# A change to a kernel

A Trainium2 kernel in raw Bass. Each change is traced through the code before it is run; then its result is given, and at the end why.

## The inputs

From the reference program:

~~~python
kernel_name = 'mk_seq_postln_d1_jaxref_r4_feef26'
_drawn_inputs = setup_inputs
def setup_inputs(seed: int=0):
    np.random.seed(seed)
    _w = jnp.asarray
    def _L0_attn_setup():
        import jax, jax.numpy as jnp
        import numpy as np
        B, N, C = (8, 1024, 256)
        key = jax.random.key(seed)
        k1, k2, k3 = jax.random.split(key, 3)
        x = jax.random.normal(k1, (B, N, C), dtype=jnp.float32)
        w_qkv = jax.random.normal(k2, (3 * C, C), dtype=jnp.float32) * C ** (-0.5)
        w_conv1 = jax.random.normal(k3, (C,), dtype=jnp.float32) * C ** (-0.5)
        return {'x': x, 'w_qkv': w_qkv, 'w_conv1': w_conv1}
    _L0_attn_in = _L0_attn_setup()
    def _L0_ffn_setup():
        import jax, jax.numpy as jnp
        import numpy as np
        D = 256
        H = 192
        E = 8
        K = 2
        NS = 2
        ROUTE_SCALE = 1.0
        def _gated_mlp(x, w1, w2):
            h = x @ w1.T
            y, g = jnp.split(h, 2, axis=-1)
            return y * jax.nn.silu(g) @ w2.T
        key = jax.random.key(seed)
        ks = jax.random.split(key, 6)
        s = 0.02
        return {'x': jax.random.normal(ks[0], (2, 256, D), jnp.float32), 'gate_w': jax.random.normal(ks[1], (E, D), jnp.float32) * s, 'W1': jax.random.normal(ks[2], (E, 2 * H, D), jnp.float32) * s, 'W2': jax.random.normal(ks[3], (E, D, H), jnp.float32) * s, 'Ws1': jax.random.normal(ks[4], (2 * NS * H, D), jnp.float32) * s, 'Ws2': jax.random.normal(ks[5], (D, NS * H), jnp.float32) * s}
    _L0_ffn_in = _L0_ffn_setup()
    _d = {'L0_attn_x': _L0_attn_in['x'], 'L0_attn_w_qkv': _L0_attn_in['w_qkv'], 'L0_attn_w_conv1': _L0_attn_in['w_conv1'], 'L0_ffn_gate_w': _L0_ffn_in['gate_w'], 'L0_ffn_W1': _L0_ffn_in['W1'], 'L0_ffn_W2': _L0_ffn_in['W2'], 'L0_ffn_Ws1': _L0_ffn_in['Ws1'], 'L0_ffn_Ws2': _L0_ffn_in['Ws2']}
    _x0 = _d['L0_attn_x']
    _d['L0_attn_x'] = jax.random.normal(jax.random.fold_in(jax.random.key(seed), 1), (2, 2048, 256), dtype=_x0.dtype)
    del _x0
    return _d
def setup_inputs(seed=0):
    import zlib
    import numpy as np
    out = dict(_drawn_inputs(seed))
    spreads = {}
    factors = {'L0_ffn_gate_w': 8.0,
     'L0_ffn_W1': 8.0,
     'L0_ffn_W2': 8.0,
     'L0_ffn_Ws1': 2.875,
     'L0_ffn_Ws2': 2.794}
    for name, (base, spread) in spreads.items():
        noise = np.random.default_rng([zlib.crc32(name.encode()), seed]).standard_normal(out[name].shape)
        drawn = base * np.exp(spread * noise) if base else spread * noise
        out[name] = jnp.asarray(drawn.astype(out[name].dtype))
    for name, factor in factors.items():
        out[name] = (out[name] * factor).astype(out[name].dtype)
    return out
~~~

## The kernel

This version passes the check below. Parts that the changes do not touch are left out, as marked.

~~~python
from contextlib import ExitStack
import numpy as np
import concourse.bass as bass
import concourse.mybir as mybir
F32 = mybir.dt.float32
F32R = mybir.dt.float32r
I32 = mybir.dt.int32
BF16 = mybir.dt.bfloat16
ALU = mybir.AluOpType
ACT = mybir.ActivationFunctionType
AX = mybir.AxisListType
RMAX = bass.bass_isa.ReduceOp.max
RADD = bass.bass_isa.ReduceOp.add
P = 128
B, N, C = 2, 2048, 256
TB = N // P
NT = B * TB
KC = C // P
E, K, H = 8, 2, 192
F = 2 * H
HS = 384
MC = HS // P
G = 4
GT = G * P
NG = NT // G
NP = NG // 2
EPS = 1e-5
NEAREST = 1.5 * 2.0 ** 23
SCALE = float(C) ** -0.5
CAP = B * N + P
BLOCKS = (K * B * N + E * (P - 1)) // P
NBK = -(-BLOCKS // 4) * 4
PAIRS = NBK // 2
IDLE = NBK - K * B * N // P
ROWS = E * CAP + IDLE * P
CX = C + 2 + E
# ... lines 37 to 40 left out
FULL = 16
# ... lines 42 to 48 stand in the diff
def closed_pairs(groups):
    return -(-((K * int(groups * GT) + E * (P - 1)) // P) // 2)
def width(j):
    return 2 if 2 * j + 1 < BLOCKS else 1
def results_signalled(pairs):
    return pairs + sum(width(j) - 1 for j in range(BY_BLOCK, pairs))
# ... lines 55 to 58 left out
def post_norm_layer(nc, x, w_qkv, w_kv_t, w_conv, gate_t, w1_t, w2_t, ws1_t, ws2_t, out):
    rows_in = nc.dram_tensor("rows_in", [ROWS, CX], F32, kind="Internal").ap()
    rows_out = nc.dram_tensor("rows_out", [OUTS, C], F32, kind="Internal").ap()
    with ExitStack() as ctx:
        def sb(name, shape, dt=F32):
            return ctx.enter_context(nc.sbuf_tensor(name, shape, dt))
        def sem(name):
            return ctx.enter_context(nc.semaphore(name))
        def pair(name):
            return [sem(f"{name}_even"), sem(f"{name}_odd")]
        xs = sb("xs", [P, NT, C])
# ... lines 70 to 72 left out
        ws1hi, ws1lo = (sb(f"ws1{n}", [P, KC, 2 * HS], F32R) for n in ("hi", "lo"))
        ws2hi, ws2lo = (sb(f"ws2{n}", [P, MC, C], F32R) for n in ("hi", "lo"))
# ... lines 75 to 80 stand in the diff
        ident = sb("ident", [P, P])
# ... lines 82 to 91 left out
        mv = sb("mv", [P, NT, 2])
# ... lines 93 to 101 left out
        rough = sb("rough", [P, NT])
# ... lines 103 to 109 left out
        logits = sb("logits", [P, G, E])
# ... lines 111 to 113 left out
        slotf = sb("slotf", [P, G, E])
        begin = sb("begin", [P, E])
# ... lines 116 to 122 left out
        onesb = sb("onesb", [P, P], BF16)
# ... lines 124 to 131 left out
        middle = sb("middle", [P, E])
# ... lines 133 to 143 left out
        clear = sb("clear", [P, CX])
        eota = sb("eota", [P, E])
        zrow = sb("zrow", [1, E], I32)
# ... lines 147 to 150 left out
        bank = ctx.enter_context(nc.psum_tensor("bank", [P, 8, 512], F32))
        banks = [bank[:, n] for n in range(8)]
# ... lines 153 to 155 left out
        sg = [mix[:, n, :] for n in range(2)]
        prod = [mix[:, 2 + n, :] for n in range(2)]
# ... lines 158 to 163 left out
        work = stage[:].rearrange("p h f -> p (h f)")
# ... lines 165 to 171 left out
        ring = [work[:, n * RING:(n + 1) * RING] for n in range(3)]
        padded = work[:, 3 * RING:3 * RING + B * TB * 32].rearrange("p (b t m) -> p b t m", b=B, m=32)
# ... lines 174 to 189 stand in the diff
        s_x = [sem(f"x_loaded{n}") for n in range(NG)]
# ... lines 191 to 194 left out
        s_pad = sem("padding_written")
# ... lines 196 to 198 left out
        s_tsh, s_tex, s_trc, s_tok = (sem(f"token_{n}") for n in ("shift", "exp", "reciprocal", "softmax"))
# ... lines 200 to 202 left out
        s_x2, s_xtp, s_xhi, s_xt = sem("x2"), sem("x2t_psum"), sem("x2t_hi"), sem("x2t")
        s_rs, s_vareps = sem("ln1_rstd"), sem("ln1_var_eps")
        s_lg, s_m = sem("logits"), sem("chosen")
        s_pos, s_slot, s_sc = sem("positions"), sem("slots"), pair("scattered")
        s_lsum, s_top8, s_idx, s_sel, s_place, s_tmp = (
            sem(f"route_{n}") for n in ("logits", "top8", "index", "masks", "places", "terms"))
        s_newton = [sem(f"ln1_newton{n}") for n in range(4)]
        s_h, s_sg, s_pr = sem("hidden_psum"), sem("silu"), sem("product")
        s_hhi, s_ht = sem("hidden_hi"), sem("hidden")
        s_z = [sem(f"shared_psum{u}") for u in range(2)]
        s_zev = [sem(f"shared_added{u}") for u in range(2)]
        s_tb, s_tbl, s_pack = sem("table_steps"), sem("block_table"), sem("experts_packed")
        s_entry, s_table = sem("block_entries"), sem("table_psum")
        s_ends = sem("ends_of_regions")
# ... lines 217 to 221 left out
        s_by, s_byev = sem("expert_out"), sem("expert_row")
# ... lines 223 to 225 left out
        s_got = [sem(f"results_added{q}") for q in range(NG - 2)]
        s_last_in = [[sem(f"last_results{n}_{k}") for k in range(K)] for n in range(4)]
        s_last_x = [sem(f"last_added{k}") for k in range(K)]
# ... lines 229 to 236 stand in the diff
        DVE = ["g_row", "g", "max", "rcp", "col", "lmax", "mrow", "neg", "prcp", "s_row", "s"]
        PE = ["g", "g_spread", "logits", "col", "r", "lmax_t", "lmax_b", "psum", "s_spread", "value"]
# ... lines 239 to 249 left out
                + [("logit", 1, t) for t in range(TB)])
# ... lines 251 to 261 stand in the diff
        def stat_at(q, h):
            return 1 + STATS.index((q, h))
        SPANS = [slice(0, FULL), slice(FULL, NBK)]
        def spread(n, k):
            at, size = n * F, SPANS[n].stop - SPANS[n].start
            return banks[3][:, at + k * size:at + (k + 1) * size]
        def hidden(g, m):
# ... lines 269 to 274 stand in the diff
            return bank_y[:, b * C:(b + 1) * C]
# ... lines 276 to 278 left out
        def parts(s1, s2, a, b, r):
# ... lines 280 to 288 left out
        def _(sp):
# ... lines 290 to 327 left out
            def load_rows(j):
                if j >= 4:
                    sp.wait_ge(s_bxp, j - 3)
                    sp.wait_ge(s_to, (j - 4) // 2 + 1)
                for b in range(2 * j, 2 * j + width(j)):
                    r = sp.value_load(brow[0:1, b:b + 1], min_val=0, max_val=ROWS - P)
                    sp.dma_start(xq[j // 2 % 2][:, b % 4], rows_in[bass.ds(r, P), :]).then_inc(s_ld[j % 4], 16)
            sp.wait_ge(s_wlo, PIECES)
            for n in range(2):
                sp.wait_ge(s_sc[n], 16 * K * G * ((FULL_AFTER + 1 - n) // 2))
# ... lines 338 to 350 stand in the diff
            sp.wait_ge(s_tbl, 2)
            for j in range(FULL // 2, PAIRS):
# ... lines 353 to 360 left out
            def store(t, tiles):
                b, j = t // TB, t % TB
                sp.dma_start(out[b].rearrange("(p j) c -> p j c", j=TB)[:, j:j + tiles, :],
                             xs[:, t:t + tiles, :]).then_inc(s_out, 16)
            def store_groups(groups):
                for q in groups:
                    sp.wait_ge(s_fin, 2 * q + 2)
# ... lines 368 to 379 stand in the diff
            sp.wait_ge(s_last, 2)
            store(NT - 2, 2)
            sp.wait_ge(s_out, 16 * (NG + 1))
        @block.gpsimd
        def _(pool):
# ... lines 385 to 470 left out
            def rough_rstd2(n):
                first, last = NEWTONS[n]
                tiles = slice(first, last)
                pool.wait_ge(s_var, stat_at(last // G - 1, 1))
                pool.tensor_scalar(ln2[0][:, tiles], mv[:, tiles, 1], EPS, None, ALU.add).then_inc(s_vare, 1)
                pool.wait_ge(s_vare, n + 1)
# ... lines 477 to 483 stand in the diff
                if j in ROUGH:
                    rough_rstd2(ROUGH[j])
                if j < BY_BLOCK:
                    pool.wait_ge(s_byev, results_signalled(j + 1))
# ... lines 488 to 493 left out
                if j in ADDS:
                    q, k = ADDS[j]
                    if k == 0:
                        for n in range(4):
                            pool.wait_ge(s_st[n], stored(n, closed_pairs(max(q + 1, FULL_AFTER - 1))))
# ... lines 499 to 504 stand in the diff
                act.wait_ge(s_raw[n], 16 * DMAS[n])
                act.activation(HI[n], RAW[n], ACT.Copy).then_inc(s_whi, 1)
# ... lines 507 to 545 left out
            def normalise(g):
# ... lines 547 to 554 left out
                ins.then_inc(s_x2, 1)
            def rows_hi(g):
                for k in range(KC):
                    act.wait_ge(s_xtp, KC * g + k + 1)
# ... lines 559 to 568 stand in the diff
            act.wait_ge(s_rs, 2)
# ... lines 570 to 572 left out
            rows_hi(0)
            high(6)
# ... lines 575 to 598 stand in the diff
                if g == 1:
                    act.wait_ge(s_pe[1], pe_at("value"))
# ... lines 601 to 608 stand in the diff
                ins.then_inc(s_fin, 1)
            def halves(q, h):
                return range(q * G + 2 * h, q * G + 2 * h + 2)
            def step(i, at):
                if (j := at(1)) is not None and j > 1:
                    block_hi(j)
                if (j := at(0)) is not None:
                    act.wait_ge(s_bh, j + 1)
                    act.activation(bsg[j % 2][:, 0:width(j)], bank_h[j % 2][:, 0:width(j), H:F], ACT.Silu).then_inc(s_bsg, 1)
                if (j := at(-1)) is not None:
                    act.wait_ge(s_bhp, j + 1)
                    act.activation(bhhi[j % 2].rearrange("p b k t -> p (b k t)")[:, 0:C * width(j)],
                                   bank_t[:, 0:C * width(j)], ACT.Copy).then_inc(s_bhhi, 1)
# ... lines 622 to 629 stand in the diff
# ... lines 630 to 645 left out
            def deviations(n):
                first, last = NEWTONS[n]
                act.wait_ge(s_var, max(stat_at(t // G, t % G // 2) for t in range(first, last)))
                act.activation(ln2[0][:, first:last], mv[:, first:last, 1], ACT.Sqrt, bias=epst[:], scale=0.25).then_inc(s_std, 1)
# ... lines 650 to 668 stand in the diff
            pe.wait_ge(s_wq, 32)
            pe.wait_ge(s_a, 1)
            for k in range(KC):
                mm = pe.matmul(banks[0][:, 0:C], first[:, k * P:(k + 1) * P], wq[:, k, :],
# ... lines 673 to 758 left out
            def transposes(g):
                pe.wait_ge(s_x2, g)
                for k in range(KC):
                    for t in range(G):
                        mm = pe.transpose(banks[k][:, t * P:(t + 1) * P], x2[g % 2][:, t, k * P:(k + 1) * P], ident[:])
                    mm.then_inc(s_xtp, 1)
            def logits_of(g):
# ... lines 766 to 810 stand in the diff
                for k in range(2):
                    mm = pe.matmul(spread(n, k), entry[:, k:k + 1].broadcast_to([P, P]), ident[:, SPANS[n]], start=True,
                                   stop=True, skip_group_check=True)
                mm.then_inc(s_table, 1)
            def group(g):
# ... lines 816 to 826 left out
                pe.wait_ge(s_ht, hidden(g, 0) + 1)
# ... lines 828 to 840 stand in the diff
                    value(1, banks[3][:, 0:C])
                pe.wait_ge(s_ht, hidden(g, 1) + 1)
# ... lines 843 to 851 left out
            def load_experts(q):
                word = pe.value_load(packed[0:1, q:q + 1], min_val=0, max_val=E ** 4 - 1)
                for k in range(4):
                    ids[4 * q + k] = pe.snap((word >> (3 * k)) & (E - 1))
            def block_transposes(j):
                pe.wait_ge(s_ld[j % 4], loaded(j))
                for b in range(width(j)):
                    for k in range(KC):
                        mm = pe.transpose(bank_x[j % 2][:, (2 * b + k) * P:(2 * b + k + 1) * P],
                                          xq[j // 2 % 2][:, (2 * j + b) % 4, k * P:(k + 1) * P], ident[:])
                mm.then_inc(s_bxp, 1)
            first_transposes()
# ... lines 864 to 873 stand in the diff
                if (j := at(0)) is not None:
                    if j % 2 == 0 and j:
# ... lines 876 to 886 stand in the diff
                        e = ids[2 * j + b]
                        for a, (bx, w, k) in enumerate(steps):
# ... lines 889 to 894 stand in the diff
                        pe.wait_ge(s_bht, j)
                    for b in range(width(j)):
                        for k in range(2):
# ... lines 898 to 905 stand in the diff
                        pe.wait_ge(s_byev, results_signalled(j - 1) + 1)
                    elif j == PAIRS - 1:
                        pe.wait_ge(s_byev, results_signalled(j - 1))
                    for b in range(width(j)):
# ... lines 910 to 913 left out
                        for a, (ht, w) in enumerate(steps):
                            mm = pe.matmul(result(j, b), ht, w[:, bass.ds(e, 1), :],
                                           start=(a == 0), stop=(a == len(steps) - 1))
                        if j >= BY_BLOCK:
                            mm.then_inc(s_by, 1)
# ... lines 919 to 924 stand in the diff
# ... lines 925 to 1040 left out
            def rows_lo(g):
                for k in range(KC):
                    vec.wait_ge(s_xhi, KC * g + k + 1)
                    ins = vec.tensor_tensor(xtlo[:, k, :], banks[k][:], xthi[:, k, :].bitcast(F32), ALU.subtract)
                ins.then_inc(s_xt, 1)
# ... lines 1046 to 1052 stand in the diff
                for t in range(G):
                    ins = vec.max(row[:, t, C + 2:CX], logits[:, t, :])
# ... lines 1055 to 1068 left out
                vec.tensor_tensor(chosen[:, 0:G * E].rearrange("p (t e) -> p t e", t=G), sel[:, 0], sel[:, 1],
# ... lines 1070 to 1084 stand in the diff
                        ins = vec.tensor_reduce(slot[:, g * G:(g + 1) * G, k:k + 1], sel[:, k], AX.X, ALU.add)
                ins.then_inc(s_slot, 1)
            steps = [0]
# ... lines 1088 to 1135 left out
            def rest_rows():
                blocks_of(ends[:, PHASES - 2], middle[:], above)
                blocks_of(ends[:, PHASES - 1], begin[:], above)
                vec.tensor_tensor(lens[:, 0], ends[:, 0], taken[:], ALU.add)
                table(vec.tensor_tensor(lens[:, 1:PHASES], ends[:, 1:PHASES], ends[:, 0:PHASES - 1], ALU.subtract))
                table(vec.tensor_tensor_scan(upto[:], unit[:], lens[:].rearrange("p h e -> p (h e)"), float(FULL), ALU.mult,
                                             ALU.add))
                vec.tensor_scalar(base[:, SEGS:SEGS + 1], upto[:, SEGS - 1:SEGS], -1.0, float(E * CAP // P), ALU.mult, ALU.add)
                table(vec.tensor_tensor(lens[:], ends[:], upto[:].rearrange("p (h e) -> p h e", e=E), ALU.subtract))
                table(vec.tensor_tensor(base[:, 0:SEGS].rearrange("p (h e) -> p h e", e=E), lens[:],
                                        eblock[:].unsqueeze(1).broadcast_to([P, PHASES, E]), ALU.add))
                table(vec.tensor_tensor(jump[:], base[:, 1:SEGS + 1], base[:, 0:SEGS], ALU.subtract))
# ... lines 1148 to 1164 stand in the diff
                vec.tensor_tensor(bxlo[j % 2][:, at], bank_x[j % 2][:, at], bxhi[j % 2][:, at].bitcast(F32),
                                  ALU.subtract).then_inc(s_bx, 1)
            def tables(g):
                if g + 1 == FULL_AFTER:
                    vec.wait_ge(s_slot, g)
                    vec.wait_ge(s_set, 2)
                    blocks_of(ends[:, 0], begin[:], above)
                elif g == FULL_AFTER:
                    full_blocks()
                elif g > FULL_AFTER:
                    vec.wait_ge(s_slot, g)
                    blocks_of(ends[:, g + 1 - FULL_AFTER], begin[:], above)
                if g == FULL_AFTER + 1:
                    full_rows()
                if g == FULL_AFTER + 2:
                    rows_of(0)
                    pack_experts(slice(0, FULL // 4))
                if g == FULL_AFTER + 3:
                    vec.wait_ge(s_wlo, PIECES)
                    for n in range(2):
                        vec.memset(bprod[n][:, :, H:2 * P], 0.0)
            def group(g):
                after = g + LN_AHEAD
                route(g)
                tables(g)
# ... lines 1190 to 1196 stand in the diff
                hidden_lo(g, 0)
# ... lines 1198 to 1209 left out
                    layer_norm(after, range(0, 2))
# ... lines 1211 to 1219 stand in the diff
                    value_spread(1, banks[3][:, C:2 * C])
# ... lines 1221 to 1226 left out
                if g > 1 and after < NG:
# ... lines 1228 to 1247 stand in the diff
                same = second[:, q % 2].unsqueeze(2)
# ... lines 1249 to 1274 left out
            def step(i, at):
# ... lines 1276 to 1280 left out
                if (j := at(0)) is not None:
                    vec.wait_ge(s_bsg, j + 1)
                    used = slice(0, width(j))
                    vec.tensor_tensor(bprod[j % 2][:, used, 0:H], bank_h[j % 2][:, used, 0:H], bsg[j % 2][:, used],
# ... lines 1285 to 1291 stand in the diff
                    vec.wait_ge(s_bhhi, j + 1)
# ... lines 1293 to 1295 left out
                    vec.tensor_tensor(bhhi[j % 2][HR:P, used, 1], split[0:HR, used, 1],
# ... lines 1297 to 1303 stand in the diff
                if i in SCALED:
                    scale_and_shift(SCALED[i])
            def statistics(q, h):
# ... lines 1307 to 1319 stand in the diff
                ins.then_inc(s_bst, 1)
# ... lines 1321 to 1324 left out
            def scale_and_shift(n):
# ... lines 1326 to 1328 left out
                if n < HIDDEN:
# ... lines 1330 to 1332 left out
                    vec.scalar_tensor_tensor(work, var, EPS, work, ALU.add, ALU.mult).then_inc(s_n[1], 1)
                    vec.wait_ge(s_n[1], n + 1)
                    vec.tensor_scalar(work, work, -0.5, 1.5, ALU.mult, ALU.add).then_inc(s_n[2], 1)
# ... lines 1336 to 1369 stand in the diff
    def laid(a, *axes):
# ... lines 1371 to 1388 left out
~~~

## The check

Each version is built for the chip and then run in the instruction-level simulator with its race detector on. The run must end, and the outputs must be finite and agree with the reference within bounds. A version can fail by a data race, a semaphore race, a deadlock, NaN or inf, wrong values, a read of memory that it has not written, or a refusal by the build. The simulator fills memory that was never written with NaN and refuses most reads of bytes that still belong to an earlier tile. The race detector takes semaphore waits and drains, with what follows from them, as order. Queue order serves between TensorE's matmuls and transposes, except in the row-tile case below; on another engine it does not order a compute instruction's write after an earlier compute instruction's read, whatever the distance. It also counts as data races, when nothing orders them, two engines on one PSUM bank and 32-partition quadrant, reads included; two matmuls from different row tiles of one tiling mode into one bank and quadrant; and two Pool instructions in which different Q7 cores both read or both write the same 16 partitions, the cores being counted from each operand's start partition. A wait on an engine's compute instruction covers its earlier compute instructions. Most reads of SBUF or PSUM bytes last written under another tensor's name are refused, padding included.

## Change 1, to the kernel above

~~~diff
--- before.py
+++ after.py
@@ -42,7 +42,9 @@
 FULL_AFTER = 3
 PHASES = NG - FULL_AFTER + 3
 SEGS = PHASES * E
-HIDDEN = 2
+HIDDEN = 3
+LAST = NG - 1
+CHUNKS = (2, 0, 1)
 HALF = NG - 0.5
 BY_BLOCK = PAIRS - 4
 assert FULL * P <= K * FULL_AFTER * GT - E * (P - 1) and FULL % 4 == 0
@@ -75,6 +77,8 @@
         x2 = [sb(f"x2_{n}", [P, G, CX]) for n in range(2)]
         xthi, xtlo = (sb(f"xt{n}", [P, KC, GT], F32R) for n in ("hi", "lo"))
         hthi, htlo = (sb(f"ht{n}", [P, MC, GT], F32R) for n in ("hi", "lo"))
+        with nc.sbuf_tensor("bx", [P, 4, GT], F32R) as bx:
+            pass
         mix = sb("mix", [P, 4, GT])
         stage = sb("stage", [P, 2, 3072])
         ones = sb("ones", [P, P])
@@ -174,16 +178,14 @@
         wvt = work[:, 3 * RING + B * TB * 32:4 * RING].rearrange("p (k c) -> p k c", k=KC)
         agent = padded[:, :, :, 0]
         by = [work[:, at_y + n * 2 * C:at_y + (n + 1) * 2 * C] for n in range(4)]
-        xthif, xtlof = (w[:].rearrange("p k t -> p (k t)") for w in (xthi, xtlo))
         hthif, htlof = (w[:].rearrange("p m t -> p (m t)") for w in (hthi, htlo))
-        bxhi, bxlo = ([w[:, n * 2 * C:(n + 1) * 2 * C] for n in range(2)] for w in (xthif, xtlof))
+        bxhi, bxlo = ([bx[:, h + n, :] for n in range(2)] for h in (0, 2))
         bhhi = [hthif[:, n * 4 * P:(n + 1) * 4 * P].rearrange("p (b k t) -> p b k t", b=2, k=2) for n in range(2)]
         bhlo = [htlof[:, n * 2 * P:(n + 1) * 2 * P].rearrange("p (b t) -> p b t", b=2) for n in range(2)]
         ln2 = [ln2t[:, n] for n in range(5)]
-        spare_mix = mix[:].rearrange("p n t -> p (n t)").rearrange("p (k j c) -> p k j c", k=K, c=C)
+        spare_rows = [work[:, n * 4 * CX:n * 4 * CX + 4 * C].rearrange("p (k j c) -> p k j c", k=K, c=C) for n in range(2)]
         def last_results(n, k):
-            tiles = slice(2 * (n % 2), 2 * (n % 2) + 2)
-            return x2[k][:, tiles, 0:C] if n < 2 else spare_mix[:, k, tiles]
+            return x2[k][:, 2 * n:2 * n + 2, 0:C] if n < 2 else spare_rows[n - 2][:, k]
         tokf = tok[:].rearrange("p b t -> p (b t)")
         bank_x, bank_h = banks[0:2], [bank[:, 2 + 2 * n:4 + 2 * n] for n in range(2)]
         bank_t, bank_y = banks[6], banks[7]
@@ -229,8 +231,10 @@
         s_bst, s_var, s_std = sem("ln2_sums"), sem("ln2_stats"), sem("ln2_std")
         s_vare, s_rough, s_last = sem("ln2_var_eps"), sem("ln2_rough"), sem("last_tiles_ready")
         s_n = [sem(f"ln2_newton{n}") for n in range(3)]
-        s_r = [sem(f"ln2_root{n}") for n in range(3)]
+        s_r = sem("ln2_root_steps")
         s_fine, s_centre = sem("ln2_rstd"), sem("last_centred")
+        s_keep, s_given = sem("last_rows_kept"), sem("results_given")
+        s_p, s_pshift = sem("ln2_pool_steps"), sem("ln2_pool_shift")
         s_shift = sem("ln2_shift")
         s_fin, s_out, s_tick = sem("ln2_ready"), sem("out_stored"), sem("wait_taken")
         block = ctx.enter_context(nc.Block())
@@ -251,11 +255,12 @@
         def dot_at(kind, b, t):
             return 1 + DOTS.index((kind, b, t))
         token_bank, max_bank, sum_bank = (banks[5], banks[3]), (banks[6], banks[3]), (banks[7], banks[3])
-        NEWTONS = [(0, 2 * G), (2 * G, 4 * G), (4 * G, 6 * G), (6 * G, 7 * G), (7 * G, NT)]
+        NEWTONS = [(0, 2 * G), (2 * G, 4 * G), (4 * G, 5 * G), (5 * G, 6 * G), (6 * G, 7 * G), (7 * G, NT)]
         MEASURED = {19: (0, 0), 20: (0, 1), 21: (1, 0), 22: (1, 1), 24: (2, 0), 25: (2, 1), 27: (3, 0), 28: (3, 1),
                     31: (4, 0), 32: (4, 1), 36: (5, 0)}
-        SCALED = {24: 0, 30: 1}
-        FINISHED = {25: (0, 0), 26: (0, 1), 27: (1, 0), 28: (1, 1), 31: (2, 0), 32: (2, 1), 33: (3, 0)}
+        SCALED = {24: 0, 30: 1, 35: 2}
+        FINISHED = {25: (0, 0), 26: (0, 1), 27: (1, 0), 28: (1, 1), 31: (2, 0), 32: (2, 1), 33: (3, 0), 34: (3, 1),
+                    36: (4, 0), 37: (4, 1)}
         STATS = [(q, h) for q in range(NG) for h in range(2)]
         def newton_of(t):
             return [n for n, (first, last) in enumerate(NEWTONS) if first <= t < last][0]
@@ -269,6 +274,16 @@
             return MC * g + m
         def buf(g, m):
             return hidden(g, m) % 2
+        def hidden_banks(g, n):
+            if g == LAST:
+                return [(banks[2], banks[3]), (banks[4], banks[5]), (banks[6], banks[0])][n]
+            return banks[4 + 2 * buf(g, n)], banks[5 + 2 * buf(g, n)]
+        def shared_bank(g, u):
+            return (banks[7], banks[1])[u] if g == LAST else banks[4 + 2 * buf(g, 1) + u]
+        def chunk(g, n):
+            return CHUNKS[n] if g == LAST else n
+        def route_bank(g):
+            return banks[7] if g == LAST else banks[2]
         def result(j, b):
             if j >= BY_BLOCK and (b or j == PAIRS - 1):
                 return banks[j % 2][:, 0:C]
@@ -338,13 +353,13 @@
             sp.wait_ge(s_tbl, 1)
             for j in range(4):
                 load_rows(j)
+            for j in range(4, FULL // 2 - 1):
+                load_rows(j)
             sp.wait_ge(s_ends, 1)
-            share_of = E // (FULL // 2 - 4)
-            for j in range(4, FULL // 2):
-                load_rows(j)
-                for e in range((j - 4) * share_of, (j - 3) * share_of):
-                    r = sp.value_load(zrow[0:1, e:e + 1], min_val=0, max_val=ROWS - P)
-                    sp.dma_start(rows_in[bass.ds(r, P), :], clear[:]).then_inc(s_pad, 16)
+            for e in range(E):
+                r = sp.value_load(zrow[0:1, e:e + 1], min_val=0, max_val=ROWS - P)
+                sp.dma_start(rows_in[bass.ds(r, P), :], clear[:]).then_inc(s_pad, 16)
+            load_rows(FULL // 2 - 1)
             for n in range(2):
                 sp.wait_ge(s_sc[n], 16 * K * G * NP)
             sp.wait_ge(s_pad, 16 * (IDLE + E))
@@ -368,12 +383,15 @@
                     store(q * G, G)
             store_groups(range(3))
             for u in range(2):
-                sp.wait_ge(s_zev[u], NG)
+                sp.wait_ge(s_zev[u], LAST)
+            sp.wait_ge(s_keep, 1)
             for n in range(2):
                 load_last(n, closed_pairs(NG - 1))
+            store_groups([3])
             load_last(2, closed_pairs(HALF))
+            store_groups([4])
             load_last(3, PAIRS)
-            store_groups([3, 4, 5, 6])
+            store_groups([5, 6])
             sp.wait_ge(s_fin, 2 * NG - 1)
             sp.wait_ge(s_last, 1)
             store(NT - G, 2)
@@ -477,7 +495,23 @@
                 pool.tensor_tensor(ln2[1][:, tiles], ln2[0][:, tiles], half[:, 0:last - first], ALU.pow).then_inc(s_rough, 1)
             ADDS = {12: (0, 0), 13: (1, 0), 14: (0, 1), 16: (1, 1), 17: (2, 0), 19: (2, 1), 20: (3, 0), 22: (3, 1), 24: (4, 0),
                     26: (4, 1), 28: (5, 0), 30: (5, 1)}
-            ROUGH = {21: 0, 27: 1}
+            ROUGH = {21: 0, 27: 1, 32: 2}
+            def scale_and_shift(n):
+                tiles, done = slice(*NEWTONS[n]), 5 * (n - HIDDEN)
+                mean, var = mv[:, tiles, 0], ln2[0][:, tiles]
+                rough, work, fine, shift = (a[:, tiles] for a in ln2[1:])
+                pool.wait_ge(s_rough, n + 1)
+                pool.tensor_tensor(work, rough, rough, ALU.mult).then_inc(s_p, 1)
+                pool.wait_ge(s_p, done + 1)
+                pool.tensor_tensor(work, work, var, ALU.mult).then_inc(s_p, 1)
+                pool.wait_ge(s_p, done + 2)
+                pool.tensor_scalar(work, work, -0.5, 1.5, ALU.mult, ALU.add).then_inc(s_p, 1)
+                pool.wait_ge(s_p, done + 3)
+                pool.tensor_tensor(fine, rough, work, ALU.mult).then_inc(s_p, 1)
+                pool.wait_ge(s_p, done + 4)
+                pool.tensor_tensor(work, mean, fine, ALU.mult).then_inc(s_p, 1)
+                pool.wait_ge(s_p, done + 5)
+                pool.tensor_scalar(shift, work, -1.0, None, ALU.mult).then_inc(s_pshift, 1)
             for j in range(PAIRS):
                 if j % 2 == 0:
                     pool.wait_ge(s_to, j // 2 + 1)
@@ -499,6 +533,15 @@
                         for u in range(2):
                             pool.wait_ge(s_zev[u], q + 1)
                     add_results(q, k)
+            tiles = slice((NG - 2) * G + 2, (NG - 1) * G)
+            for k in range(K):
+                pool.wait_ge(s_last_in[1][k], 16)
+                if k:
+                    pool.wait_ge(s_given, k)
+                pool.tensor_tensor(xs[:, tiles, :], xs[:, tiles, :], last_results(1, k), ALU.add).then_inc(s_given, 1)
+            for n in (HIDDEN, HIDDEN + 1):
+                rough_rstd2(n)
+                scale_and_shift(n)
         @block.scalar
         def _(act):
             def high(n):
@@ -559,10 +602,10 @@
                     act.activation(xthi[:, k, :], banks[k][:], ACT.Copy).then_inc(s_xhi, 1)
             def silu(g, m):
                 act.wait_ge(s_h, hidden(g, m) + 1)
-                act.activation(sg[buf(g, m)], banks[5 + 2 * buf(g, m)][:], ACT.Silu).then_inc(s_sg, 1)
+                act.activation(sg[buf(g, m)], hidden_banks(g, m)[1][:], ACT.Silu).then_inc(s_sg, 1)
             def hidden_hi(g, m):
                 act.wait_ge(s_pr, hidden(g, m) + 1)
-                act.activation(hthi[:, m, :], prod[buf(g, m)], ACT.Copy).then_inc(s_hhi, 1)
+                act.activation(hthi[:, chunk(g, m), :], prod[buf(g, m)], ACT.Copy).then_inc(s_hhi, 1)
             def block_hi(j):
                 act.wait_ge(s_bxp, j + 1)
                 act.activation(bxhi[j % 2][:, 0:C * width(j)], bank_x[j % 2][:, 0:C * width(j)], ACT.Copy).then_inc(s_bxhi, 1)
@@ -575,24 +618,20 @@
             statistics(1)
             high(7)
             act.preload_act_table(ACT.Silu)
-            for g in range(NG):
+            for g in range(LAST):
                 if 2 <= g <= 3:
                     high(6 + g)
                 silu(g, 0)
                 hidden_hi(g, 0)
                 silu(g, 1)
-                if g != 1 and g + 1 < NG:
+                if g != 1:
                     normalise(g + 1)
                 hidden_hi(g, 1)
                 if g == 1:
                     normalise(2)
                 silu(g, 2)
                 hidden_hi(g, 2)
-                if g + 1 < NG:
-                    rows_hi(g + 1)
-                else:
-                    block_hi(0)
-                    block_hi(1)
+                rows_hi(g + 1)
                 if g == 0:
                     value_exp(1)
                     act.preload_act_table(ACT.Silu)
@@ -601,8 +640,16 @@
                     act.activation(att[:], banks[3][:, 0:C], ACT.Copy).then_inc(s_row1, 1)
                 if g + LN_AHEAD < NG:
                     statistics(g + LN_AHEAD)
+            block_hi(0)
+            block_hi(1)
+            act.wait_ge(s_x2, LAST)
+            act.activation(xs[:, LAST * G:NT, :], x2[LAST % 2][:, :, 0:C], ACT.Copy).then_inc(s_keep, 1)
             def finish_tiles(tiles):
-                act.wait_ge(s_shift, newton_of(tiles[0]) + 1)
+                n = newton_of(tiles[0])
+                if n < HIDDEN:
+                    act.wait_ge(s_shift, n + 1)
+                else:
+                    act.wait_ge(s_pshift, n + 1 - HIDDEN)
                 for t in tiles:
                     ins = act.activation(xs[:, t, :], xs[:, t, :], ACT.Identity, bias=ln2[4][:, t:t + 1],
                                          scale=ln2[3][:, t:t + 1])
@@ -622,8 +669,6 @@
                 if (j := at(0)) is not None and j % 2 == 0:
                     act.wait_ge(s_below, j // 2 + 1)
                     act.activation(tanh[:], below[:], ACT.Tanh, scale=0.5).then_inc(s_tanh, 1)
-                if i == PAIRS:
-                    act.preload_act_table(ACT.Sqrt)
                 if (j := at(-2)) is not None:
                     if j < BY_BLOCK:
                         act.wait_ge(s_by, results_signalled(j + 1))
@@ -650,19 +695,19 @@
             def finish(q):
                 for h in range(2):
                     finish_tiles(halves(q, h))
-            finish_tiles(halves(3, 1))
-            deviations(2)
-            finish(4)
-            deviations(3)
+            for m in range(MC):
+                silu(LAST, m)
+                hidden_hi(LAST, m)
+            act.preload_act_table(ACT.Sqrt)
             finish(5)
             finish(6)
-            deviations(4)
+            deviations(5)
             act.activation(ln2[4][:, NT - G:NT - G + 1], mv[:, NT - G, 0:1], ACT.Copy, scale=-1.0).then_inc(s_centre, 1)
             act.wait_ge(s_centre, 1)
             act.activation(xs[:, NT - G, :], xs[:, NT - G, :], ACT.Identity,
                            bias=ln2[4][:, NT - G:NT - G + 1]).then_inc(s_centre, 1)
             act.wait_ge(s_centre, 2)
-            act.wait_ge(s_fine, len(NEWTONS))
+            act.wait_ge(s_fine, HIDDEN + 1)
             act.activation(xs[:, NT - G, :], xs[:, NT - G, :], ACT.Copy, scale=ln2[3][:, NT - G:NT - G + 1]).then_inc(s_fin, 1)
         @block.tensor
         def _(pe):
@@ -766,45 +811,50 @@
                 if g:
                     pe.wait_ge(s_slot, g)
                 pe.wait_ge(s_xt, g + 1)
+                if g == LAST:
+                    pe.wait_ge(s_zev[1], g)
                 for t in range(G):
                     steps = [(xt, k) for xt in (xthi, xtlo) for k in range(KC)]
                     for a, (xt, k) in enumerate(steps):
-                        mm = pe.matmul(banks[2][:, t * 2 * E:(t + 1) * 2 * E], xt[:, k, t * P:(t + 1) * P],
+                        mm = pe.matmul(route_bank(g)[:, t * 2 * E:(t + 1) * 2 * E], xt[:, k, t * P:(t + 1) * P],
                                        gate[:, k].rearrange("p h e -> p (h e)"),
                                        start=(a == 0), stop=(a == len(steps) - 1))
                 mm.then_inc(s_lg, 1)
-            def first_layer(g, m):
-                if hidden(g, m) >= 2:
+            def first_layer(g, m, parts=(0, 1)):
+                if g < LAST and hidden(g, m) >= 2:
                     pe.wait_ge(s_pr, hidden(g, m) - 1)
                 if g == 0 and m == 1:
                     pe.wait_ge(s_row0, 1)
-                for h, (o, bank) in enumerate (((m * P, banks[4 + 2 * buf(g, m)]), (HS + m * P, banks[5 + 2 * buf(g, m)]))):
-                    if m == 0 and g:
+                for h in parts:
+                    o, bank = h * HS + chunk(g, m) * P, hidden_banks(g, m)[h]
+                    if m == 0 and 0 < g < LAST:
                         pe.wait_ge(s_zev[h], g)
                     steps = [(w, xt, k) for w, xt in ((ws1hi, xthi), (ws1hi, xtlo), (ws1lo, xthi)) for k in range(KC)]
                     for a, (w, xt, k) in enumerate(steps):
                         mm = pe.matmul(bank[:], w[:, k, o:o + P], xt[:, k, :],
                                        start=(a == 0), stop=(a == len(steps) - 1))
-                mm.then_inc(s_h, 1)
+                if 1 in parts:
+                    mm.then_inc(s_h, 1)
             def places(g):
                 pe.wait_ge(s_m, g + 1)
-                at = banks[2][:, 64:64 + (G + 1) * E]
+                at = route_bank(g)[:, 64:64 + (G + 1) * E]
                 pe.matmul(at, trib[:], chosen[:], start=True, stop=False)
                 for d in range(1, G + 1):
                     mm = pe.matmul(at[:, d * E:], onesb[:], chosen[:, 0:(G + 1 - d) * E], start=False, stop=(d == G))
                 if g == NG - 1:
                     for t in range(2):
-                        mm = pe.matmul(banks[2][:, 64 + (G + 1) * E:64 + (G + 2) * E], onesb[:],
+                        mm = pe.matmul(route_bank(g)[:, 64 + (G + 1) * E:64 + (G + 2) * E], onesb[:],
                                        chosen[:, t * E:(t + 1) * E], start=(t == 0), stop=(t == 1))
                 mm.then_inc(s_pos, 1)
-            def second_layer(g, t, chunks):
-                bank = banks[4 + 2 * buf(g, 1) + t // 2]
-                for m in chunks:
+            def second_layer(g, t, order):
+                bank = shared_bank(g, t // 2)
+                for n in order:
+                    m = chunk(g, n)
                     steps = [(hthi, ws2hi), (htlo, ws2hi), (hthi, ws2lo)]
                     for a, (ht, w) in enumerate(steps):
                         mm = pe.matmul(bank[:, (t % 2) * C:(t % 2 + 1) * C], ht[:, m, t * P:(t + 1) * P],
-                                       w[:, m, :], start=(t % 2 == 0 and m == 0 and a == 0),
-                                       stop=(m == MC - 1 and a == len(steps) - 1), skip_group_check=True)
+                                       w[:, m, :], start=(t % 2 == 0 and n == 0 and a == 0),
+                                       stop=(n == MC - 1 and a == len(steps) - 1), skip_group_check=True)
                 return mm
             def spread_table(n):
                 pe.wait_ge(s_entry, n + 1)
@@ -828,13 +878,7 @@
                 pe.wait_ge(s_pr, hidden(g, 1) + 1)
                 for t in range(G):
                     second_layer(g, t, [0])
-                if g + 1 < NG:
-                    transposes(g + 1)
-                else:
-                    block_transposes(0)
-                    block_transposes(1)
-                    pe.wait_ge(s_pack, 1)
-                    load_experts(0)
+                transposes(g + 1)
                 if g == 0:
                     token_maxima(1)
                 if g == 1:
@@ -864,10 +908,15 @@
             warm(8, banks[4])
             token_row(1)
             warm(12, banks[4])
-            for g in range(NG):
+            for g in range(LAST):
                 group(g)
+            pe.wait_ge(s_xt, NG)
+            block_transposes(0)
+            block_transposes(1)
+            logits_of(LAST)
+            pe.wait_ge(s_pack, 1)
+            load_experts(0)
             pe.wait_ge(s_wlo, PIECES)
-            pe.wait_ge(s_slot, NG)
             def step(i, at):
                 if (j := at(1)) is not None and j > 1:
                     block_transposes(j)
@@ -876,11 +925,11 @@
                         if 2 * j == FULL:
                             pe.wait_ge(s_pack, 2)
                         load_experts(j // 2)
-                    if j == 2:
+                    if j == 4:
                         spread_table(1)
                     if j == 1:
                         for u in range(2):
-                            pe.wait_ge(s_zev[u], NG)
+                            pe.wait_ge(s_zev[u], LAST)
                     pe.wait_ge(s_bx, j + 1)
                     steps = [(bx, w, k) for bx, w in ((bxhi, w1hi), (bxlo, w1hi), (bxhi, w1lo)) for k in range(KC)]
                     for b in range(width(j)):
@@ -889,6 +938,8 @@
                             mm = pe.matmul(bank_h[j % 2][:, b, 0:F], bx[j % 2][:, (2 * b + k) * P:(2 * b + k + 1) * P],
                                            w[:, bass.ds(e, 1), k, :], start=(a == 0), stop=(a == len(steps) - 1))
                     mm.then_inc(s_bh, 1)
+                    if j == 0:
+                        places(LAST)
                 if (j := at(-1)) is not None:
                     pe.wait_ge(s_bpr, j + 1)
                     if j >= 1:
@@ -898,8 +949,12 @@
                             mm = pe.transpose(bank_t[:, (2 * b + k) * P:(2 * b + k + 1) * P],
                                               bprod[j % 2][:, b, k * P:(k + 1) * P], ident[:])
                     mm.then_inc(s_bhp, 1)
+                    if j == PAIRS - 1:
+                        first_layer(LAST, 0, [0])
                 if (j := at(-2)) is not None:
                     pe.wait_ge(s_bht, j + 1)
+                    if j == 0:
+                        pe.wait_ge(s_slot, NG)
                     if 1 <= j <= BY_BLOCK:
                         pe.wait_ge(s_byev, results_signalled(j))
                     elif j > BY_BLOCK and j < PAIRS - 1:
@@ -919,6 +974,17 @@
                     if j < BY_BLOCK:
                         mm.then_inc(s_by, 1)
             pairs(step)
+            first_layer(LAST, 0, [1])
+            first_layer(LAST, 1)
+            pe.wait_ge(s_byev, results_signalled(PAIRS - 1))
+            first_layer(LAST, 2)
+            pe.wait_ge(s_byev, results_signalled(PAIRS))
+            for n in range(MC):
+                pe.wait_ge(s_ht, hidden(LAST, n) + 1)
+                for t in range(G):
+                    mm = second_layer(LAST, t, [n])
+                    if n == MC - 1 and t % 2:
+                        mm.then_inc(s_z[t // 2], 1)
         @block.vector
         def _(vec):
             vec.wait_ge(s_wq, 32)
@@ -1046,7 +1112,7 @@
             def route(g):
                 row = x2[g % 2]
                 vec.wait_ge(s_lg, g + 1)
-                vec.tensor_reduce(logits[:], banks[2][:, 0:2 * G * E].rearrange("p (t h e) -> p t e h", t=G, h=2), AX.X,
+                vec.tensor_reduce(logits[:], route_bank(g)[:, 0:2 * G * E].rearrange("p (t h e) -> p t e h", t=G, h=2), AX.X,
                                   ALU.add).then_inc(s_lsum, 1)
                 vec.wait_ge(s_lsum, g + 1)
                 vec.sem_inc(s_tick, 1)
@@ -1070,15 +1136,15 @@
                                   ALU.add).then_inc(s_m, 1)
             def slots(g):
                 vec.wait_ge(s_pos, g + 1)
-                vec.tensor_tensor(slotf[:], banks[2][:, 64:64 + G * E].rearrange("p (t e) -> p t e", t=G),
+                vec.tensor_tensor(slotf[:], route_bank(g)[:, 64:64 + G * E].rearrange("p (t e) -> p t e", t=G),
                                   begin[:].unsqueeze(1).broadcast_to([P, G, E]), ALU.add).then_inc(s_place, 1)
                 vec.wait_ge(s_place, g + 1)
                 for k in range(K):
                     ins = vec.tensor_tensor(sel[:, k], sel[:, k], slotf[:], ALU.mult)
                 ins.then_inc(s_tmp, 1)
                 if g == NG - 1:
-                    vec.tensor_tensor(middle[:], begin[:], banks[2][:, 64 + (G + 1) * E:64 + (G + 2) * E], ALU.add)
-                vec.tensor_tensor(begin[:], begin[:], banks[2][:, 64 + G * E:64 + (G + 1) * E], ALU.add)
+                    vec.tensor_tensor(middle[:], begin[:], route_bank(g)[:, 64 + (G + 1) * E:64 + (G + 2) * E], ALU.add)
+                vec.tensor_tensor(begin[:], begin[:], route_bank(g)[:, 64 + G * E:64 + (G + 1) * E], ALU.add)
                 vec.wait_ge(s_tmp, g + 1)
                 for k in range(K):
                     with nc.allow_low_precision(reason="row numbers below 2**24: exact"):
@@ -1148,17 +1214,21 @@
                 entries(SEGS, upto[:], base[:, 0:1])
             def product(g, m):
                 vec.wait_ge(s_sg, hidden(g, m) + 1)
-                vec.tensor_tensor(prod[buf(g, m)], banks[4 + 2 * buf(g, m)][:], sg[buf(g, m)],
+                vec.tensor_tensor(prod[buf(g, m)], hidden_banks(g, m)[0][:], sg[buf(g, m)],
                                   ALU.mult).then_inc(s_pr, 1)
             def hidden_lo(g, m):
                 vec.wait_ge(s_hhi, hidden(g, m) + 1)
-                vec.tensor_tensor(htlo[:, m, :], prod[buf(g, m)], hthi[:, m, :].bitcast(F32),
+                c = chunk(g, m)
+                vec.tensor_tensor(htlo[:, c, :], prod[buf(g, m)], hthi[:, c, :].bitcast(F32),
                                   ALU.subtract).then_inc(s_ht, 1)
             def add_routed_input(g, u):
-                bank = banks[4 + 2 * buf(g, 1) + u]
+                tiles = slice(g * G + 2 * u, g * G + 2 * u + 2)
+                rows = xs[:, tiles, :] if g == LAST else x2[g % 2][:, 2 * u:2 * u + 2, 0:C]
+                if g == LAST:
+                    vec.wait_ge(s_keep, 1)
                 vec.wait_ge(s_z[u], g + 1)
-                vec.tensor_tensor(xs[:, g * G + 2 * u:g * G + 2 * u + 2, :], bank[:].rearrange("p (t c) -> p t c", t=2),
-                                  x2[g % 2][:, 2 * u:2 * u + 2, 0:C], ALU.add).then_inc(s_zev[u], 1)
+                vec.tensor_tensor(xs[:, tiles, :], shared_bank(g, u)[:].rearrange("p (t c) -> p t c", t=2), rows,
+                                  ALU.add).then_inc(s_zev[u], 1)
             def block_lo(j):
                 vec.wait_ge(s_bxhi, j + 1)
                 at = slice(0, C * width(j))
@@ -1190,7 +1260,7 @@
                 if g == 1:
                     layer_norm(after, range(0, 2))
                 product(g, 0)
-                if g != 1 and g + 1 < NG:
+                if g != 1:
                     inverse_std(g + 1)
                 if g == 0:
                     token_logits(1, range(6, 11))
@@ -1211,9 +1281,6 @@
                 slots(g)
                 if g == 0:
                     token_max(1)
-                if g + 1 == NG:
-                    vec.wait_ge(s_slot, NG)
-                    vec.tensor_copy(zrow[:], begin[0:1, :]).then_inc(s_ends, 1)
                 if g:
                     hidden_lo(g, 1)
                 if g == 1:
@@ -1228,20 +1295,22 @@
                     layer_norm(after, range(2, G))
                 if g:
                     hidden_lo(g, 2)
-                if g + 1 < NG:
-                    rows_lo(g + 1)
+                rows_lo(g + 1)
                 if g == 0:
                     layer_norm(after, range(2, G))
-                if g + 1 == NG:
-                    block_lo(0)
-                    block_lo(1)
-                    rest_rows()
                 for u in range(2):
                     add_routed_input(g, u)
             rows_lo(0)
             token_logits(1, range(0, 6))
-            for g in range(NG):
+            for g in range(LAST):
                 group(g)
+            block_lo(0)
+            block_lo(1)
+            route(LAST)
+            tables(LAST)
+            slots(LAST)
+            vec.wait_ge(s_slot, NG)
+            vec.tensor_copy(zrow[:], begin[0:1, :]).then_inc(s_ends, 1)
             def destinations(q):
                 quad = slice(4 * q, 4 * q + 4)
                 rows = xq[q % 2]
@@ -1285,7 +1354,7 @@
                                       ALU.mult).then_inc(s_bpr, 1)
                     if j % 2 and j < PAIRS - 1:
                         weights(j // 2)
-                    if j == 2:
+                    if j == 4:
                         rows_of(1)
                 if (j := at(-1)) is not None:
                     split = bank_t.rearrange("p (b k t) -> p b k t", b=2, k=2)
@@ -1297,7 +1366,9 @@
                                       bhhi[j % 2][0:HR, used, 1].bitcast(F32), ALU.subtract).then_inc(s_bht, 1)
                 if i == PAIRS - 1:
                     weights(i // 2)
-                if i == 3:
+                if i == 1:
+                    rest_rows()
+                if i == 5:
                     pack_experts(slice(FULL // 4, NBK // 4))
                 if i in MEASURED:
                     statistics(*MEASURED[i])
@@ -1307,13 +1378,17 @@
                 n = 2 * (q - (NG - 2)) + h
                 if n < 0:
                     vec.wait_ge(s_got[q], 16 * K)
+                elif n == 1:
+                    vec.wait_ge(s_given, K)
                 else:
                     tiles = slice(q * G + 2 * h, q * G + 2 * h + 2)
+                    if q == LAST:
+                        vec.wait_ge(s_zev[h], NG)
                     for k in range(K):
                         vec.wait_ge(s_last_in[n][k], 16)
                         vec.tensor_tensor(xs[:, tiles, :], xs[:, tiles, :], last_results(n, k),
                                           ALU.add).then_inc(s_last_x[k], 1)
-                        vec.wait_ge(s_last_x[k], n + 1)
+                        vec.wait_ge(s_last_x[k], max(n, 1))
                 at = 2 * (stat_at(q, h) % 2)
                 for t in range(2):
                     ins = vec.bn_stats(bst[:, at + t, :], xs[:, q * G + 2 * h + t, :])
@@ -1336,34 +1411,39 @@
                     vec.wait_ge(s_n[2], n + 1)
                     vec.tensor_tensor(fine, rough, work, ALU.mult).then_inc(s_fine, 1)
                 else:
-                    done = n + 1 - HIDDEN
-                    vec.wait_ge(s_std, done)
-                    vec.reciprocal(rough, std).then_inc(s_r[0], 1)
-                    vec.wait_ge(s_r[0], done)
-                    vec.scalar_tensor_tensor(work, var, EPS, rough, ALU.add, ALU.mult).then_inc(s_r[1], 1)
-                    vec.wait_ge(s_r[1], done)
-                    vec.scalar_tensor_tensor(work, work, 0.25, std, ALU.mult, ALU.add).then_inc(s_r[2], 1)
-                    vec.wait_ge(s_r[2], done)
+                    vec.wait_ge(s_std, 1)
+                    vec.reciprocal(rough, std).then_inc(s_r, 1)
+                    vec.wait_ge(s_r, 1)
+                    vec.scalar_tensor_tensor(work, var, EPS, rough, ALU.add, ALU.mult).then_inc(s_r, 1)
+                    vec.wait_ge(s_r, 2)
+                    vec.scalar_tensor_tensor(work, work, 0.25, std, ALU.mult, ALU.add).then_inc(s_r, 1)
+                    vec.wait_ge(s_r, 3)
                     vec.reciprocal(fine, work).then_inc(s_fine, 1)
-                vec.wait_ge(s_fine, n + 1)
-                if n < len(NEWTONS) - 1:
+                if n < HIDDEN:
+                    vec.wait_ge(s_fine, n + 1)
                     vec.scalar_tensor_tensor(shift, mean, -1.0, fine, ALU.mult, ALU.mult).then_inc(s_shift, 1)
-            def finish(n, tiles):
-                vec.wait_ge(s_fine, n + 1)
+            def finish(tiles):
+                vec.wait_ge(s_fine, HIDDEN + 1)
                 for t in tiles:
                     ins = vec.tensor_scalar(xs[:, t, :], xs[:, t, :], mv[:, t, 0:1], ln2[3][:, t:t + 1], ALU.subtract, ALU.mult)
                 ins.then_inc(s_last, 1)
             pairs(step)
             statistics(5, 1)
+            product(LAST, 0)
             statistics(6, 0)
-            scale_and_shift(2)
+            hidden_lo(LAST, 0)
+            product(LAST, 1)
+            hidden_lo(LAST, 1)
+            product(LAST, 2)
             statistics(6, 1)
-            scale_and_shift(3)
+            hidden_lo(LAST, 2)
+            for u in range(2):
+                add_routed_input(LAST, u)
             statistics(7, 0)
             statistics(7, 1)
-            scale_and_shift(4)
-            finish(4, [NT - 3])
-            finish(4, [NT - 2, NT - 1])
+            scale_and_shift(len(NEWTONS) - 1)
+            finish([NT - 3])
+            finish([NT - 2, NT - 1])
 def kernel(**inputs):
     import concourse.bacc as bacc
     from concourse.bass_utils import run_bass_kernel_spmd
~~~

### Trace

1. Hunks in order.
- Constants: `HIDDEN` 3, `LAST` 7, `CHUNKS` (2,0,1).
- `bx` [P,4,512] F32R is allocated and released just before `mix`. `bxhi`/`bxlo` leave `xthi`/`xtlo` for it. `spare_rows` moves from `mix` to `work`.
- Semaphores: one `s_r`; new `s_keep`, `s_given`, `s_p`, `s_pshift`.
- `NEWTONS` has 6 entries; `SCALED`, `FINISHED` extended.
- Bank helpers for group 7: hidden (2,3),(4,5),(6,0); shared 7,1; route 7.
- SP: load 7 follows the padding; stores and last loads interleave.
- Pool: adds tiles 26,27 and normalises groups 5,6.
- ACT, PE, DVE: the expert pairs go first; group 7's shared MLP runs after the pairs, except PE's `first_layer(LAST, 0, [0])`, which stands in the pair loop. `rest_rows`, `rows_of(1)`, `pack_experts` move to steps 1, 4, 5.

2. Constants: BLOCKS = (8192+1016)//128 = 71, NBK 72, PAIRS 36, BY_BLOCK 32, `width(35)` = 1. results_signalled(35) = 38 and (36) = 39.

3. `bx` and `mix` are both 8192 bytes per partition, so `mix` should take the released bytes: rows 0,1 are `sg`/`bxhi`, rows 2,3 `prod`/`bxlo`. Does the first `bx` write follow the last `mix` read? On ACT `block_hi(0)` follows `hidden_hi(6,2)`, which waited `s_pr` 21, so both products reading `sg` are over. `block_lo` writes `prod` bytes that DVE itself read in `hidden_lo(6,1)` and `(6,2)`. Queue order does not serve there, but `hidden_lo` raises `s_ht`, PE's second layer needs it, and `add_routed_input(6,u)` waits `s_z[u]` 7 before `block_lo(0)`. ACT's reads of `prod` precede `block_hi`, whose result `block_lo` subtracts. Closed. Other aliases of `mix` in left-out lines cannot be checked; the old code loaded result rows into it while pairs ran, which suggests none is live there.

4. The way back: `silu(7,0)`, hidden 21, buffer 1, writes `sg[1]` = `bxhi[1]`. It waits `s_h` 22, raised by `first_layer(LAST,0,[1])` after every pair matmul on PE, and PE had waited `s_bx` 36 for DVE's reads. `sg` and `prod` are rewritten whole under `mix` before being read, and `bx` is written by `block_hi`/`block_lo` over exactly the width that is read. No foreign name is read.

5. Inside the last MLP, `product(7,2)` rewrites `prod[1]` that `hidden_lo(7,0)` read on DVE, and PE's `s_h` 24 does not depend on `s_ht`. Is there a chain? `product(7,1)` raises `s_pr` 23 after `hidden_lo(7,0)`; ACT's `hidden_hi(7,1)` waits it and raises `s_hhi` 23; DVE waits that in `hidden_lo(7,1)`, before `product(7,2)`. A wait on a compute instruction covers that engine's earlier compute instructions, so the order holds. `silu(7,2)` rewriting `sg[1]` follows `hidden_hi(7,0)`'s wait for `s_pr` 22.

6. `hthi` chunks 0,1 hold `bhhi`, `htlo` chunk 0 holds `bhlo`. Hidden 0 goes to chunk 2, hidden 1 to chunk 0, both after `s_h` from PE past all pairs. Weights use `chunk(g, m)` for both layers, and `second_layer` starts with n = 0 and stops with n = 2, so sums match. The bank's start flag comes at t = 0 or 2 only; the second tile finds clear bits and overwrites, as the Trainium skill's PSUM page allows for disjoint columns.

7. Bank 7 at the start: `logits_of(7)` waits `s_zev[1]` 7, the reader of group 6's shared bank 7 (hidden(6,1) = 19, buffer 1). `places(7)` waits `s_m` 8, after DVE read the logits. The first `result` into bank 7, step 2, waits `s_slot` 8, after `slotf`, `middle` and `begin` read it. Bank 2 for pair 0: `logits_of(7)` waited `s_slot` 7. Banks 0,1: `s_xt` 8 precedes `block_transposes(0)`. Bank 6 at step 1 follows the `s_zev` 7 waits.

8. Banks at the end: `first_layer(LAST,0,[0])` into bank 2 follows `s_bpr` 36; banks 3,4,5 likewise. Bank 6 follows `s_bht` 36. Bank 0 last held result (34,1), covered by `s_byev` 38. Banks 7 and 1, with (34,0) and (35,0), follow 39. DVE reads bank 7 after `s_z[0]`, raised at n = 2, t = 1, while PE goes on in bank 1. No collision.

9. `spread_table(1)` at pair 4 writes bank 3 from column 384. Pair 2's readers ended by `s_bpr` 3 in step 3. DVE's `rows_of(1)` follows `bprod(4)`, so ACT's silu of bank 3 is over. PE's next write there, pair 6, waits `s_bx` 7. If `block_lo(6)` stands in DVE's step 5, as PE's and ACT's `at(1)` do, it follows `rows_of(1)` of step 4. The DVE lines for `at(1)` are left out.

10. Can the front loop lock? PE step 0 needs `s_pack` 1 (tables(5)) and `s_m` 8, which DVE reaches after `block_lo(1)`; `slots(7)` needs `s_pos` 8 from the same step. `spread_table(1)` needs `s_entry` 2 from DVE step 1. SP needs `s_tbl` 2 only for load 8; loads 4 to 6 need `s_to` up to 2 from the early steps, and `s_ends` is raised before the DVE pairs. `s_pack` 2 comes at step 5, needed at pair 8. No cycle.

11. `s_keep`: ACT overwrites xs tiles 28–31, which its own `normalise(7)` read. It waits `s_x2` 7, the count `transposes(7)` also uses, so reads are complete. SP waits `s_keep`, all `s_sc` and `s_zev` 7 before loading over x2. The copy covers ACT's reads of x2; PE's transposes precede `rows_hi(7)`. The route columns start at C while the loads take 0:C.

12. Last loads: closed_pairs(7) = 32, (7.5) = 34. `spare_rows[n]` has stride 4·CX, the shape of the `xq` slots; its definition is left out. Pairs 32,33 use slot 0 and 34,35 slot 1, so the waits for 34 and 36 stored pairs fit that layout.

13. Pool tail: tiles 26,27 wait `s_last_in[1][k]`, downstream of `s_zev` 7; the second add waits `s_given` 1. DVE waits 2. `s_vare` and `s_rough` reach 4 and 5 for n = 3, 4. `s_p` counts 1–5 then 6–10, each rewrite of `work` waiting for the previous reader. ACT waits `s_pshift` 1, 2. All operands are SBUF, legal for Pool.

14. Tail counts: `s_last_x` is 1, 2, 3 for n = 0, 2, 3, matching `max(n, 1)`. `s_fine` is 3 + 1. `s_fin` is 10 + 4 + 1 = 15; stores number 7 + 2 = 9 = NG+1. SP's `store_groups([4])` needs ACT steps 36,37, which need DVE step 35 and Pool's rough 2 at j = 32 after DVE step 32. Neither needs the later SP loads. Pool's rough 4 needs statistics(6,1), which needs `s_given`, raised earlier in Pool. ACT's `finish` follows all silus. The chain terminates.

15. Weighing: no fault is met. The riskiest access is `product(7,2)` over `prod[1]` on DVE, closed by `vec.wait_ge(s_hhi, hidden(g, m) + 1)` in `hidden_lo(7,1)`. What remains is the left-out aliases of `mix` and `work`. The forecast is a pass.

Verdict before the run: it passes the check (chance of passing: 80 in 100).

### Result

The version passed the check. It also gave the right result on a Trainium2 chip.

## Why change 1 passed

A near version failed with a data race:

~~~text
PsumBankConflict: PSUM bank conflict (core 0): PE WRITE(bank) and the earlier DVE READ(bank) both use PSUM bank 3, partitions 0-31, and nothing orders them: the earlier instruction is DVE instruction #538 and engine PE is only synchronized with DVE instructions through #533.
Prior Instruction I-8606 : DVE TensorTensor wait:S[expert_silu]>=3 out=[dt.float32@stage_set+2896:[[6144, 128], [256, 2], [1, 192]]] in=[dt.float32@bank_set+1024:[[4096, 128], [512, 2], [1, 192]], dt.float32@stage_set+2128:[[6144, 128], [1, 384]]] op=AluOpType.mult  update:S[expert_product]++1
[cut]
~~~

From that version to this one:

~~~diff
--- before.py
+++ after.py
@@ -926,4 +926,6 @@
                             pe.wait_ge(s_pack, 2)
                         load_experts(j // 2)
+                    if j == 4:
+                        spread_table(1)
                     if j == 1:
                         for u in range(2):
@@ -939,6 +941,4 @@
                     if j == 0:
                         places(LAST)
-                    if j == 3:
-                        spread_table(1)
                 if (j := at(-1)) is not None:
                     pe.wait_ge(s_bpr, j + 1)
@@ -1355,5 +1355,5 @@
                     if j % 2 and j < PAIRS - 1:
                         weights(j // 2)
-                    if j == 3:
+                    if j == 4:
                         rows_of(1)
                 if (j := at(-1)) is not None:
@@ -1369,5 +1369,5 @@
                 if i == 1:
                     rest_rows()
-                if i == 4:
+                if i == 5:
                     pack_experts(slice(FULL // 4, NBK // 4))
                 if i in MEASURED:
~~~

The place that broke in the near version is `spread_table(1)`. It writes bank 3 from column 384, which is also the second bank of `bank_h[0]`, used by even pairs.

The passing code calls it at `if j == 4:`, before pair 4's matmuls. PE's preceding step runs the part for pair 2 under `at(-1)`, whose `pe.wait_ge(s_bpr, j + 1)` asks for 3. DVE's multiply of pair 2 is then over, and so is ACT's Silu, since that multiply waited `s_bsg` 3.

The near version called it at `j == 3`, after pair 3's matmuls but ahead of that wait in the same step. The printed part of its message names pair 2's multiply against a PE write of bank 3: DVE #538 waits `S[expert_silu]>=3` and reads offset 1024 with stride 512, so banks 2 and 3, while PE is synchronized only through #533. The rule is the checker's: two engines may not use one bank and quadrant unordered, whatever the columns. The PSUM page of the Trainium skill says the same of the chip.

`rows_of(1)` moves to `j == 4` too. Bank 3's next PE writer after its read is then pair 6, behind `s_bx` 7. Called at 3, the read would have faced pair 4, which waits only for `s_bx` 5; that second hazard is likely, not run.

The trace in hindsight. No step that the result turned on is false. Step 9 decided the case: "Pair 2's readers ended by `s_bpr` 3 in step 3" is the order the near version lacked. Its protection of the later `rows_of(1)` read rests on the left-out DVE lines for `at(1)`, as it says. Steps 3, 12 and 15 also leave open the aliases of `mix` and `work` and the layout of `xq`; the pass shows no race or foreign read there in the simulator, and the separate chip run gave the right result. The trace ranked `product(7,2)` as riskiest, which is soundly closed in step 5, but the near run failed at bank 3.

To carry over. When a small PSUM write is moved to another trip of a pipelined loop, check which trip parity owns that bank and whether the wait for its last reader stands before the write in the same engine's program, then do the same for the table's own read against the next writer.
